# A change to a kernel

A Trainium2 kernel in Tile for eight cores. Each change is traced through the code before it is run; then its result is given, and at the end why.

## The inputs

From the reference program:

~~~python
kernel_name = 'mk_xattn_ffn_d1_seqx_r4_336b1c'
~~~

The reference program's inputs, by name, type and shape, before any split over the cores:

~~~text
x: bfloat16 [8, 256, 256]
ctx_1024: bfloat16 [8, 256, 256]
L0_xattn_W_q: bfloat16 [256, 256]
L0_xattn_W_k: bfloat16 [256, 256]
L0_xattn_W_v: bfloat16 [256, 256]
L0_xattn_b_v: bfloat16 [256]
L0_xattn_W_o: bfloat16 [256, 256]
L0_xattn_b_o: bfloat16 [256]
L0_ffn_wg: bfloat16 [256, 8]
L0_ffn_w1: bfloat16 [8, 256, 1024]
L0_ffn_b1: bfloat16 [8, 1024]
L0_ffn_w2: bfloat16 [8, 1024, 256]
L0_ffn_b2: bfloat16 [8, 256]
~~~

## The kernel

This version passes the check below.

~~~python
import contextlib
import numpy as np
import ml_dtypes
import concourse.bass as bass
from concourse import mybir
BF = mybir.dt.bfloat16
F32 = mybir.dt.float32
I32 = mybir.dt.int32
U32 = mybir.dt.uint32
ET = mybir.EngineType
ALU = mybir.AluOpType
ACT = mybir.ActivationFunctionType
AX = mybir.AxisListType
R8 = ("core_a", "core_b", "hbm")
NEG = -1.0e30
C_ID, C_KR, A_END = 0, 128, 130
C_N0, C_N1, C_T0, C_T1, C_US, C_ON, C_IO, C_E8, C_END = 0, 128, 256, 384, 512, 640, 768, 1280, 1288
def input_shard_spec():
    return {"x": (R8, None, None), "ctx_1024": (R8, None, None)}
def _tables():
    p = np.arange(128)[:, None]
    f = np.arange(128)[None, :]
    a = np.zeros((128, A_END), np.float32)
    a[:, C_ID:C_ID + 128] = p == f
    a[:, C_KR] = -(p[:, 0] % 32 == 16).astype(np.float32)
    c = np.zeros((128, C_END), np.float32)
    strict = np.where(f < p, 0.0, NEG)
    first = strict.copy()
    first[0, 0] = 0.0
    c[:, C_N0:C_N0 + 128] = first
    c[:, C_N1:C_N1 + 128] = strict
    c[:, C_T0:C_T0 + 128] = first.T
    c[:, C_T1:C_T1 + 128] = strict.T
    c[:, C_US:C_US + 128] = p < f
    c[:, C_ON:C_ON + 128] = 1.0
    c[:, C_IO:C_IO + 512] = np.arange(512)[None, :] - 256.0
    c[:, C_E8:C_E8 + 8] = np.arange(8)[None, :]
    rank = np.zeros((8, 128, 8), np.float32)
    for r in range(8):
        rank[r, :, :r] = 1.0
    bf = ml_dtypes.bfloat16
    return a.astype(bf), c.astype(bf), rank
def kernel(tc, ins, outs):
    nc = tc.nc
    out = outs[0]
    V, S, G, T = nc.vector, nc.scalar, nc.gpsimd, nc.tensor
    atab, ctab, rtab = _tables()
    atab = nc.inline_tensor(atab, "atab")
    ctab = nc.inline_tensor(ctab, "ctab")
    rtab = nc.inline_tensor(rtab, "rtab")
    with contextlib.ExitStack() as es:
        cp = es.enter_context(tc.tile_pool(name="consts", bufs=1))
        wp = es.enter_context(tc.tile_pool(name="weights", bufs=1))
        ap = es.enter_context(tc.tile_pool(name="acts", bufs=1))
        tp = es.enter_context(tc.tile_pool(name="tmp", bufs=2))
        ps1 = contextlib.ExitStack()
        ps = ps1.enter_context(tc.tile_pool(name="ps", bufs=1, space=bass.MemoryType.PSUM))
        def big(name, shape=(128, 1024), dt=F32):
            return ps.tile(list(shape), dt, tag="w", bufs=2, name=name)
        def ex(name, shape=(128, 512), dt=F32):
            return ps.tile(list(shape), dt, tag="e", bufs=2, name=name)
        def one(name, shape=(128, 512), dt=F32):
            return ps.tile(list(shape), dt, tag="q", bufs=2, name=name)
        S.preload_act_table_set("natural_log_exp_and_others")
        x_sb = ap.tile([128, 2, 256], BF, name="x_sb")
        c_sb = ap.tile([128, 2, 256], BF, name="c_sb")
        cta = cp.tile([128, A_END], BF, name="cta")
        ct = cp.tile([128, C_END], BF, name="ct")
        wraw = {n: wp.tile([128, 2, 256], BF, name="w" + n) for n in "qkvo"}
        ld = lambda n: ins["L0_xattn_W_" + n][:, :].rearrange("(k p) f -> p k f", p=128)
        rt = cp.tile([128, 8], F32, name="rt")
        brow = cp.tile([1, 2, 256], BF, name="brow")
        wg = wp.tile([128, 2, 8], BF, name="wg")
        b1raw = cp.tile([64, 128], BF, name="b1raw")
        b2sb = cp.tile([8, 256], BF, name="b2sb")
        nc.sync.dma_start(out=x_sb[:], in_=ins["x"][0].rearrange("(a p) d -> p a d", p=128))
        nc.scalar.dma_start(out=c_sb[:], in_=ins["ctx_1024"][0].rearrange("(a p) d -> p a d", p=128))
        nc.sync.dma_start(out=cta[:], in_=atab[:, :])
        nc.sync.dma_start(out=wraw["q"][:], in_=ld("q"))
        nc.sync.dma_start(out=wraw["k"][:], in_=ld("k"))
        nc.sync.dma_start(out=ct[:], in_=ctab[:, :])
        nc.sync.dma_start(out=wraw["v"][:], in_=ld("v"))
        nc.sync.dma_start(out=brow[:, 0, :], in_=ins["L0_xattn_b_v"][:].unsqueeze(0))
        nc.sync.dma_start(out=brow[:, 1, :], in_=ins["L0_xattn_b_o"][:].unsqueeze(0))
        nc.sync.dma_start(out=wraw["o"][:], in_=ld("o"))
        nc.sync.dma_start(out=wg[:], in_=ins["L0_ffn_wg"][:, :].rearrange("(k p) e -> p k e", p=128))
        pid = nc.sync.partition_id()
        nc.sync.dma_start(out=rt[:], in_=rtab[bass.ds(pid, 1), :, :].rearrange("o p r -> (o p) r"))
        nc.sync.dma_start(out=b1raw[:], in_=ins["L0_ffn_b1"][:, :].rearrange("e (t p) -> (e t) p", p=128))
        nc.sync.dma_start(out=b2sb[:], in_=ins["L0_ffn_b2"][:, :])
        w1, w2 = [], []
        for e in range(8):
            a = wp.tile([128, 2, 1024], BF, name=f"w1_{e}")
            b = wp.tile([128, 8, 256], BF, name=f"w2_{e}")
            nc.sync.dma_start(out=a[:], in_=ins["L0_ffn_w1"][e].rearrange("(k p) h -> p k h", p=128))
            nc.sync.dma_start(out=b[:], in_=ins["L0_ffn_w2"][e].rearrange("(k p) h -> p k h", p=128))
            w1.append(a)
            w2.append(b)
        ident = cta[:, C_ID:C_ID + 128]
        ones = ct[:, C_ON:C_ON + 128]
        ustrict = ct[:, C_US:C_US + 128]
        zz = cp.tile([128, 512], BF, name="zz")
        wqp = wp.tile([128, 2, 16, 32], BF, name="wqp")
        wkp = wp.tile([128, 2, 16, 32], BF, name="wkp")
        krow = cp.tile([128, 1], F32, name="krow")
        eps = cp.tile([128, 1], F32, name="eps")
        mpad = ap.tile([128, 2, 16, 32], BF, name="mpad")
        va = ap.tile([128, 2, 16, 17], BF, name="va")
        xn = ap.tile([128, 2, 256], BF, name="xn")
        cT = ap.tile([128, 2, 256], BF, name="cT")
        xT = ap.tile([128, 2, 256], BF, name="xT")
        kb = ap.tile([128, 4, 256], BF, name="kb")
        qb = ap.tile([128, 4, 256], BF, name="qb")
        qb2 = ap.tile([128, 4, 256], BF, name="qb2")
        pT = ap.tile([128, 3, 16, 128], BF, name="pT")
        mtmp = ap.tile([128, 2, 2, 2, 4], F32, name="mtmp")
        b1T = cp.tile([128, 64], F32, name="b1T")
        b2T = cp.tile([128, 2, 8], F32, name="b2T")
        wgc = wp.tile([128, 2, 8], F32, name="wgc")
        wgh = wp.tile([128, 2, 2, 8], BF, name="wgh")
        acc = ap.tile([128, 2, 256], F32, name="acc")
        accT = ap.tile([128, 2, 256], BF, name="accT")
        x2 = ap.tile([128, 2, 256], BF, name="x2")
        at = ap.tile([128, 2, 256], BF, name="at")
        aT = ap.tile([128, 2, 256], BF, name="aT")
        rden = ap.tile([128, 2, 16], F32, name="rden")
        mx = ap.tile([128, 2, 8], F32, name="mx")
        idx = ap.tile([128, 2, 8], U32, name="idx")
        rs2 = ap.tile([128, 2], F32, name="rs2")
        V.memset(zz[:], 0.0)
        V.memset(wqp[:], 0.0)
        V.memset(eps[:], 1e-5)
        G.memset(wkp[:], 0.0)
        G.memset(mpad[:], 0.0)
        G.memset(va[:, :, :, 16:17], 1.0)
        vcopy = lambda o, i: V.tensor_copy(out=o, in_=i)
        scopy = lambda o, i: S.copy(out=o, in_=i)
        def mask4(c):
            return ct[:, c:c + 128].unsqueeze(1).to_broadcast([128, 4, 128])
        def transp_t(w, src, t):
            for k in range(2):
                T.transpose(w[:, k, :], src[:, t, k * 128:(k + 1) * 128], ident)
        sched = tc.manual_schedule(engines={ET.PE, ET.DVE, ET.Activation})
        sched.__enter__()
        warm = big("warm")
        for i in range(8):
            T.matmul(warm[:, 0:512], lhsT=zz[:, 0:128], rhs=zz[:], start=True, stop=True)
        mv1 = tp.tile([128, 2, 2], F32, name="mv1")
        for t in range(2):
            st = tp.tile([128, 6], F32, name=f"st1{t}", tag="st")
            V.bn_stats(out=st[:], in_=x_sb[:, t, :])
            V.bn_aggr(out=mv1[:, t, :], in_=st[:])
        rs1 = tp.tile([128, 2], F32, name="rs1")
        S.activation(out=rs1[:], in_=mv1[:, :, 1], func=ACT.Ln, bias=eps[:])
        S.activation(out=rs1[:], in_=rs1[:], func=ACT.Exp, scale=-0.5)
        cps_ = [ex(f"tpc{t}", (128, 2, 128), BF) for t in range(2)]
        for t in range(2):
            transp_t(cps_[t], c_sb, t)
        for t in range(2):
            scopy(cT[:, :, t * 128:(t + 1) * 128], cps_[t][:])
        for t in range(2):
            V.tensor_scalar(out=xn[:, t, :], in0=x_sb[:, t, :], scalar1=mv1[:, t, 0:1], scalar2=rs1[:, t:t + 1], op0=ALU.subtract, op1=ALU.mult)
        V.tensor_copy(out=krow[:], in_=cta[:, C_KR:C_KR + 1])
        V.tensor_scalar(out=wqp[:, :, :, 0:16], in0=wraw["q"][:].rearrange("p k (h c) -> p k h c", c=16), scalar1=0.25, scalar2=None, op0=ALU.mult)
        S.copy(out=wkp[:, :, :, 0:16], in_=wraw["k"][:].rearrange("p k (h c) -> p k h c", c=16))
        xps_ = [ex(f"tpx{t}", (128, 2, 128), BF) for t in range(2)]
        for t in range(2):
            transp_t(xps_[t], xn, t)
            vcopy(xT[:, :, t * 128:(t + 1) * 128], xps_[t][:])
        qps = [one(f"qps{i}", (128, 2, 256)) for i in range(2)]
        kps = big("kps")
        for q in range(4):
            for k in range(2):
                T.matmul(kps[:, q * 256:(q + 1) * 256], lhsT=wkp[:, k, 4 * q:4 * q + 4, :].rearrange("p h c -> p (h c)"), rhs=cT[:, k, :], start=(k == 0), stop=(k == 1))
        for q in range(4):
            for k in range(2):
                T.matmul(qps[q // 2][:, q % 2, :], lhsT=wqp[:, k, 4 * q:4 * q + 4, :].rearrange("p h c -> p (h c)"), rhs=xT[:, k, :], start=(k == 0 and q % 2 == 0), stop=(k == 1), skip_group_check=True)
        for hf in range(2):
            S.activation(out=kb[:, 2 * hf:2 * hf + 2, :].rearrange("p q t -> p (q t)"), in_=kps[:, hf * 512:(hf + 1) * 512], func=ACT.Identity, bias=krow[:])
        for i in range(2):
            V.tensor_copy(out=qb[:, 2 * i:2 * i + 2, :], in_=qps[i][:])
        def vproj():
            vps = ex("vps", (128, 2, 256))
            for t in range(2):
                T.matmul(vps[:, t], lhsT=ones[0:1, :], rhs=brow[:, 0, :], start=True, stop=False)
                for k in range(2):
                    T.matmul(vps[:, t], lhsT=cT[:, k, t * 128:(t + 1) * 128], rhs=wraw["v"][:, k, :], start=False, stop=(k == 1))
            S.copy(out=va[:, :, :, 0:16], in_=vps[:].rearrange("p t (h c) -> p t h c", c=16))
        def sunit(nm, t, jt, jp, mask):
            sp = big(nm)
            for q in range(4):
                for j2 in range(2):
                    j = 2 * jp + j2
                    o = j2 * 512 + q * 128
                    T.matmul(sp[:, o:o + 128], lhsT=qb[32 * j:32 * j + 32, q, t * 128:(t + 1) * 128], rhs=kb[32 * j:32 * j + 32, q, jt * 128:(jt + 1) * 128], start=(q == 0 or mask is None), stop=(mask is None), skip_group_check=True)
            if mask is not None:
                for j2 in range(2):
                    T.matmul(sp[:, j2 * 512:(j2 + 1) * 512], lhsT=ident, rhs=mask4(mask), start=False, stop=True, skip_group_check=True)
            return sp
        def tunit(blk, kt, t, jp, mask):
            for j2 in range(2):
                j = 2 * jp + j2
                sp = ex(f"t{blk}_{j}")
                for q in range(4):
                    T.matmul(sp[:, q * 128:(q + 1) * 128], lhsT=kb[32 * j:32 * j + 32, q, kt * 128:(kt + 1) * 128], rhs=qb2[32 * j:32 * j + 32, q, t * 128:(t + 1) * 128], start=(q == 0 or mask is None), stop=(mask is None), skip_group_check=True)
                if mask is not None:
                    T.matmul(sp[:], lhsT=ident, rhs=mask4(mask), start=False, stop=True, skip_group_check=True)
                S.activation(out=pT[:, blk].rearrange("p (q j) i -> p j q i", j=4)[:, j], in_=sp[:].rearrange("p (q i) -> p q i", q=4), func=ACT.Exp)
        mx4 = mpad[:].rearrange("p t (q j) c -> p t j q c", j=4)
        def rmax(dst, sp):
            V.tensor_reduce(out=dst, in_=sp[:].rearrange("p (j q i) -> p j q i", j=2, q=4), axis=AX.X, op=ALU.max)
        def addmax(t, jp, eng):
            P = slice(64 * jp, 64 * jp + 64)
            for q in range(4):
                T.matmul(qps[q // 2][P, q % 2, t * 128:(t + 1) * 128], lhsT=mpad[:, t, 4 * q + 2 * jp:4 * q + 2 * jp + 2, :].rearrange("p h c -> p (h c)"), rhs=ident, start=False, stop=True, skip_group_check=True)
            for i in range(2):
                eng(qb2[P, 2 * i:2 * i + 2, t * 128:(t + 1) * 128], qps[i][P, :, t * 128:(t + 1) * 128])
        def max0(jp, sp):
            rmax(mx4[:, 0, 2 * jp:2 * jp + 2, :, 16], sp)
        def max1(jp, s0, s1):
            if s0 is not None:
                rmax(mtmp[:, jp, 0], s0)
            if s1 is not None:
                rmax(mtmp[:, jp, 1], s1)
                V.tensor_tensor(out=mx4[:, 1, 2 * jp:2 * jp + 2, :, 16], in0=mtmp[:, jp, 0], in1=mtmp[:, jp, 1], op=ALU.max)
        sc = sunit("sc", 0, 0, 0, C_N0)
        sa = sunit("sa", 1, 0, 0, None)
        max0(0, sc)
        vproj()
        max1(0, sa, None)
        sa2 = sunit("sa2", 1, 1, 0, C_N1)
        addmax(0, 0, scopy)
        tunit(0, 0, 0, 0, C_T0)
        max1(0, None, sa2)
        sb = sunit("sb", 1, 0, 1, None)
        max1(1, sb, None)
        addmax(1, 0, scopy)
        sb2 = sunit("sb2", 1, 1, 1, C_N1)
        tunit(1, 0, 1, 0, None)
        max1(1, None, sb2)
        sd = sunit("sd", 0, 0, 1, C_N0)
        tunit(2, 1, 1, 0, C_T1)
        max0(1, sd)
        addmax(1, 1, scopy)
        tunit(1, 0, 1, 1, None)
        tunit(2, 1, 1, 1, C_T1)
        addmax(0, 1, vcopy)
        tunit(0, 0, 0, 1, C_T0)
        def small_setup():
            wsum = big("wsum", (128, 8))
            for k in range(2):
                T.matmul(wsum[:], lhsT=ones, rhs=wg[:, k, :], start=(k == 0), stop=(k == 1))
            V.scalar_tensor_tensor(out=wgc[:], in0=wsum[:].unsqueeze(1).to_broadcast([128, 2, 8]), scalar=-1.0 / 256, in1=wg[:], op0=ALU.mult, op1=ALU.add)
            V.tensor_copy(out=wgh[:, 0], in_=wgc[:])
            V.tensor_tensor(out=wgh[:, 1], in0=wgc[:], in1=wgh[:, 0], op=ALU.subtract)
            bp = big("bp", (128, 64), BF)
            T.transpose(bp[:], b1raw[:], ident[0:64, 0:64])
            b2p = big("b2p", (128, 2, 8), BF)
            for m in range(2):
                T.transpose(b2p[:, m, :], b2sb[:, m * 128:(m + 1) * 128], ident[0:8, 0:8])
            V.tensor_copy(out=b1T[:], in_=bp[:])
            V.tensor_copy(out=b2T[:], in_=b2p[:])
        small_setup()
        avp = {}
        def av(t):
            a = avp[t] = one(f"avp{t}")
            for j in range(4):
                for q in range(4):
                    h = 4 * q + j
                    o = a[:, h * 17:h * 17 + 17]
                    if t == 0:
                        T.matmul(o, lhsT=pT[:, 0, h, :], rhs=va[:, 0, h, :], start=True, stop=True)
                    else:
                        T.matmul(o, lhsT=pT[:, 1, h, :], rhs=va[:, 0, h, :], start=True, stop=False)
                        T.matmul(o, lhsT=pT[:, 2, h, :], rhs=va[:, 1, h, :], start=False, stop=True)
        def norm(t):
            av4 = avp[t][:, 0:272].rearrange("p (h c) -> p h c", c=17)
            V.reciprocal(out=rden[:, t, :], in_=av4[:, :, 16])
            V.tensor_tensor(out=at[:, t].rearrange("p (h c) -> p h c", c=16), in0=av4[:, :, 0:16], in1=rden[:, t, :].unsqueeze(2).to_broadcast([128, 16, 16]), op=ALU.mult)
        def attT(t):
            w = ex(f"tpa{t}", (128, 2, 128), BF)
            transp_t(w, at, t)
            scopy(aT[:, :, t * 128:(t + 1) * 128], w[:])
        ow = {}
        def oproj(t):
            ts_ = slice(t * 128, (t + 1) * 128)
            w = ow[t] = big(f"ow{t}")
            for m in range(2):
                o = w[:, 512 + m * 128:512 + (m + 1) * 128]
                T.matmul(o, lhsT=x_sb[:, t, m * 128:(m + 1) * 128], rhs=ident, start=True, stop=False)
                T.matmul(o, lhsT=brow[:, 1, m * 128:(m + 1) * 128], rhs=ones[0:1, :], start=False, stop=False)
                for k in range(2):
                    T.matmul(o, lhsT=wraw["o"][:, k, m * 128:(m + 1) * 128], rhs=aT[:, k, ts_], start=False, stop=(k == 1))
            scopy(accT[:, :, ts_], w[:, 512:768].rearrange("p (m t) -> p m t", m=2))
            T.matmul(w[:, 0:256], lhsT=ones[0:1, :], rhs=brow[:, 1, :], start=True, stop=False)
            for k in range(2):
                T.matmul(w[:, 0:256], lhsT=aT[:, k, ts_], rhs=wraw["o"][:, k, :], start=False, stop=(k == 1))
            V.tensor_tensor(out=acc[:, t], in0=w[:, 0:256], in1=x_sb[:, t], op=ALU.add)
        def logits(t):
            lps = one(f"lps{t}", (128, 8))
            for i in range(4):
                k, hl = i % 2, i // 2
                T.matmul(lps[:], lhsT=accT[:, k, t * 128:(t + 1) * 128], rhs=wgh[:, hl, k, :], start=(i == 0), stop=(i == 3))
            V.max(out=mx[:, t, :], in_=lps[:])
            V.max_index(out=idx[:, t, :], in_max=mx[:, t, :], in_values=lps[:])
        mv2 = tp.tile([128, 2, 2], F32, name="mv2")
        def stats(t):
            st = tp.tile([128, 6], F32, name=f"st2{t}", tag="st")
            V.bn_stats(out=st[:], in_=acc[:, t])
            V.bn_aggr(out=mv2[:, t, :], in_=st[:])
            S.activation(out=rs2[:, t:t + 1], in_=mv2[:, t, 1:2], func=ACT.Ln, bias=eps[:])
            S.activation(out=rs2[:, t:t + 1], in_=rs2[:, t:t + 1], func=ACT.Exp, scale=-0.5)
        def norm2(t):
            V.tensor_scalar(out=x2[:, t], in0=acc[:, t], scalar1=mv2[:, t, 0:1], scalar2=rs2[:, t:t + 1], op0=ALU.subtract, op1=ALU.mult)
        av(1)
        norm(1)
        av(0)
        attT(1)
        norm(0)
        oproj(1)
        attT(0)
        logits(1)
        stats(1)
        oproj(0)
        norm2(1)
        logits(0)
        ps1.close()
        ps = es.enter_context(tc.tile_pool(name="ps2", bufs=1, space=bass.MemoryType.PSUM))
        def bank(name, tag, bufs, shape=(128, 2, 256), dt=F32):
            return ps.tile(list(shape), dt, tag=tag, bufs=bufs, name=name)
        e8 = ct[:, C_E8:C_E8 + 8].unsqueeze(1).unsqueeze(1).to_broadcast([128, 2, 2, 8])
        msk = ap.tile([128, 2, 2, 8], BF, name="msk")
        m12 = ap.tile([128, 2, 8], BF, name="m12")
        cum = ap.tile([128, 2, 2, 8], BF, name="cum")
        idf = ap.tile([128, 2, 2], F32, name="idf")
        V.tensor_copy(out=idf[:], in_=idx[:, :, 0:2].rearrange("p t k -> p k t"))
        i4 = idf[:].unsqueeze(3).to_broadcast([128, 2, 2, 8])
        V.tensor_tensor(out=msk[:], in0=e8, in1=i4, op=ALU.is_equal)
        V.tensor_tensor(out=m12[:], in0=msk[:, 0], in1=msk[:, 1], op=ALU.add)
        V.tensor_tensor(out=cum[:], in0=e8, in1=i4, op=ALU.is_gt)
        ra = bank("ra", "d", 2, (128, 512))
        cb = bank("cb", "d", 2, (128, 512))
        for k in range(2):
            T.matmul(ra[:, 0:16], lhsT=ustrict, rhs=msk[:, k].rearrange("p t e -> p (t e)"), start=(k == 0), stop=False, skip_group_check=True)
        for k in range(2):
            T.matmul(ra[:, 8:16], lhsT=ones, rhs=msk[:, k, 0, :], start=False, stop=(k == 1), skip_group_check=True)
        for t in range(2):
            T.matmul(cb[:, 0:8], lhsT=ones, rhs=m12[:, t, :], start=(t == 0), stop=(t == 1))
        for k in range(2):
            for t in range(2):
                T.matmul(cb[:, 8:16], lhsT=ones, rhs=cum[:, k, t, :], start=(k == 0 and t == 0), stop=(k == 1 and t == 1))
        for t in range(2):
            T.matmul(cb[:, 16:32], lhsT=ones, rhs=msk[:, :, t, :], start=(t == 0), stop=(t == 1))
        lq = ra[:, 16:48].rearrange("p (k t e) -> p k t e", k=2, t=2)
        T.matmul(ra[:, 16:48], lhsT=ustrict, rhs=msk[:].rearrange("p k t e -> p (k t e)"), start=True, stop=False, skip_group_check=True)
        T.matmul(lq[:, :, 1, :], lhsT=ones, rhs=msk[:, :, 0, :], start=False, stop=True, skip_group_check=True)
        lsel = ap.tile([128, 2, 8], F32, name="lsel")
        V.scalar_tensor_tensor(out=lsel[:], in0=m12[:], scalar=-256.0, in1=ra[:, 0:16].rearrange("p (t e) -> p t e", t=2), op0=ALU.mult, op1=ALU.add)
        pe_ = ap.tile([128, 2, 8, 256], BF, name="pe_")
        def onehot(e):
            for t in range(2):
                V.tensor_scalar(out=pe_[:, t, e, :], in0=ct[:, C_IO:C_IO + 256], scalar1=lsel[:, t, e:e + 1], scalar2=None, op0=ALU.is_equal)
        onehot(0)
        ni = ap.tile([1, 16], I32, name="ni")
        V.tensor_scalar(out=ni[:, 0:8], in0=cb[0:1, 0:8], scalar1=1.0, scalar2=None, op0=ALU.max)
        V.tensor_copy(out=ni[:, 8:16], in_=cb[0:1, 8:16])
        stats(0)
        norm2(0)
        offc = ap.tile([128, 24], F32, name="offc")
        V.tensor_copy(out=offc[:], in_=cb[:, 8:32])
        onehot(1)
        why = "counts and prefix sums of the 512 local assignments"
        for eng, et in ((T, ET.PE), (V, ET.DVE), (S, ET.Activation)):
            _, nv = nc.values_load_multi_w_load_instructions(ni[0:1, 0:8], [et], min_val=1, max_val=256, skip_runtime_bounds_check_because=why)
            for g in range(2):
                eng.move_shape([eng.shape_register(4 * g + i) for i in range(4)], [[(1, nv[4 * g + i])] for i in range(4)])
            if et != ET.PE:
                for g in range(2):
                    eng.move_shape([eng.shape_register(8 + 4 * g + i) for i in range(4)], [[(1, nv[4 * g + i]), (256, 2)] for i in range(4)])
        onehot(2)
        lp = ap.tile([128, 2, 2, 8], F32, name="lp")
        V.tensor_copy(out=lp[:], in_=lq)
        cnt = ap.tile([128, 16], F32, name="cnt")
        G.tensor_copy(out=cnt[:], in_=offc[:, 8:24])
        call = ap.tile([128, 8, 16], F32, name="call")
        with tc.collective(replica_groups=[list(range(8))], shared_outs=[call[:]], sems=1) as cc:
            (recv,) = cc.sems
            inc = cc.remote_dma_broadcast_einops(call[:], cnt[:], remote_sem=recv, repeat="R p f -> S p R f")
            cc.wait_inc(recv, inc, acquire=[call[:]])
        df = ap.tile([128, 2], F32, name="df")
        rr = ap.tile([128, 2, 2], F32, name="rr")
        g1 = ap.tile([128, 2, 2], F32, name="g1")
        prod = ap.tile([128, 2, 2, 2, 8], F32, name="prod")
        ro = ap.tile([128, 2, 8], F32, name="ro")
        slot = ap.tile([128, 2, 2, 2], F32, name="slot")
        cw = ap.tile([128, 8, 16], F32, name="cw")
        gk = ap.tile([128, 2, 2], F32, name="gk")
        gm = ap.tile([128, 2, 2, 512], BF, name="gm")
        G.tensor_tensor(out=df[:], in0=mx[:, :, 1], in1=mx[:, :, 0], op=ALU.subtract)
        G.tensor_tensor(out=df[:], in0=df[:], in1=rs2[:], op=ALU.mult)
        G.tensor_tensor(out=ro[:], in0=lsel[:], in1=offc[:, 0:8].unsqueeze(1).to_broadcast([128, 2, 8]), op=ALU.add)
        G.tensor_tensor(out=prod[:, 0], in0=msk[:], in1=ro[:].unsqueeze(1).to_broadcast([128, 2, 2, 8]), op=ALU.mult)
        def addtree(z, n):
            while n > 1:
                n //= 2
                G.tensor_tensor(out=z(0, n), in0=z(0, n), in1=z(n, 2 * n), op=ALU.add)
        addtree(lambda a, b: prod[:, 0, :, :, a:b], 8)
        G.tensor_tensor(out=cw[:], in0=call[:], in1=rt[:].unsqueeze(2).to_broadcast([128, 8, 16]), op=ALU.mult)
        G.tensor_tensor(out=cw[:, :, 8:16], in0=cw[:, :, 8:16], in1=call[:, :, 0:8], op=ALU.add)
        addtree(lambda a, b: cw[:, a:b], 8)
        G.tensor_tensor(out=prod[:, 1], in0=lp[:], in1=cw[:, 0].rearrange("p (k e) -> p k e", k=2).unsqueeze(2).to_broadcast([128, 2, 2, 8]), op=ALU.add)
        G.tensor_tensor(out=prod[:, 1], in0=prod[:, 1], in1=msk[:], op=ALU.mult)
        addtree(lambda a, b: prod[:, 1, :, :, a:b], 8)
        G.tensor_scalar(out=gk[:], in0=prod[:, 1, :, :, 0], scalar1=512.0, scalar2=None, op0=ALU.is_lt)
        def gates():
            S.activation(out=rr[:, 1, :], in_=df[:], func=ACT.Exp)
            V.tensor_scalar(out=rr[:, 0, :], in0=rr[:, 1, :], scalar1=1.0, scalar2=None, op0=ALU.add)
            V.reciprocal(out=g1[:, 0, :], in_=rr[:, 0, :])
            V.tensor_tensor(out=g1[:, 1, :], in0=g1[:, 0, :], in1=rr[:, 1, :], op=ALU.mult)
            G.tensor_tensor(out=gk[:], in0=gk[:], in1=g1[:], op=ALU.mult)
        def gmat(t, k):
            V.tensor_scalar(out=gm[:, t, k, :], in0=ct[:, C_IO:C_IO + 512], scalar1=prod[:, 0, k, t, 0:1], scalar2=gk[:, k, t:t + 1], op0=ALU.is_equal, op1=ALU.mult)
            if k:
                V.tensor_tensor(out=gm[:, t, 0], in0=gm[:, t, 0], in1=gm[:, t, 1], op=ALU.add)
        yy = [bank(f"y{i}", f"y{i}", 1) for i in range(2)]
        xd = ap.tile([128, 8, 2, 256], BF, name="xd")
        yT = ap.tile([128, 2, 768], BF, name="yT")
        hT = ap.tile([128, 2, 8, 256], BF, name="hT")
        r1 = lambda eng, a, e: a.shape_from_register(eng.shape_register(e))
        r2 = lambda eng, a, e: a.shape_from_register(eng.shape_register(8 + e))
        def dispatch(e):
            d = bank(f"d{e}", "d", 2)
            for m in range(2):
                for t in range(2):
                    T.matmul(r1(T, d[:, m], e), lhsT=x2[:, t, m * 128:(m + 1) * 128], rhs=r1(T, pe_[:, t, e], e), start=(t == 0), stop=(t == 1), skip_group_check=True)
            if e % 2:
                S.activation(out=r2(S, xd[:, e], e), in_=r2(S, d[:], e), func=ACT.Copy)
            else:
                V.tensor_copy(out=r2(V, xd[:, e], e), in_=r2(V, d[:], e))
        def layer1(e):
            for hp in range(4):
                h = bank(f"h{e}_{hp}", "h", 4)
                for j in range(2):
                    ht = 2 * hp + j
                    for k in range(2):
                        T.matmul(r1(T, h[:, j], e), lhsT=w1[e][:, k, ht * 128:(ht + 1) * 128], rhs=r1(T, xd[:, e, k], e), start=(k == 0), stop=(k == 1), skip_group_check=True)
                for j in range(2):
                    ht = 2 * hp + j
                    bias = b1T[:, e * 8 + ht:e * 8 + ht + 1]
                    if j:
                        S.activation(out=r1(S, hT[:, e % 2, ht], e), in_=r1(S, h[:, j], e), func=ACT.Relu, bias=bias)
                    else:
                        V.tensor_scalar(out=r1(V, hT[:, e % 2, ht], e), in0=r1(V, h[:, j], e), scalar1=bias, scalar2=0.0, op0=ALU.add, op1=ALU.max)
        def layer2(e):
            y = yy[e % 2]
            for m in range(2):
                for ht in range(8):
                    T.matmul(r1(T, y[:, m], e), lhsT=w2[e][:, ht, m * 128:(m + 1) * 128], rhs=r1(T, hT[:, e % 2, ht], e), start=(ht == 0), stop=(ht == 7), skip_group_check=True)
            for m in range(2):
                S.activation(out=yT[:, m, bass.ds(offv[e], 256)], in_=y[:, m], func=ACT.Identity, bias=b2T[:, m, e:e + 1])
        gT = ap.tile([128, 4, 256], BF, name="gT")
        def gtrans(t):
            for st in range(4):
                T.transpose(gp[:, st, t * 128:(t + 1) * 128], gm[:, t, 0, st * 128:(st + 1) * 128], ident)
        dispatch(0)
        dispatch(1)
        onehot(3)
        dispatch(2)
        for y in yy:
            T.matmul(y[:].rearrange("p a b -> p (a b)"), lhsT=zz[:, 0:128], rhs=zz[:], start=True, stop=True)
        layer1(0)
        onehot(4)
        _, offv = nc.values_load_multi_w_load_instructions(ni[0:1, 8:16], [ET.Activation], min_val=0, max_val=512, skip_runtime_bounds_check_because=why)
        for e in range(8):
            if e + 3 < 8:
                dispatch(e + 3)
            if e + 5 < 8:
                onehot(e + 5)
            if e == 1:
                gates()
            if 3 <= e < 7:
                gmat((e - 3) // 2, (e - 3) % 2)
            if e + 1 < 8:
                layer1(e + 1)
            layer2(e)
        gp = bank("gp", "d", 2, (128, 4, 256), BF)
        gtrans(0)
        gtrans(1)
        V.tensor_copy(out=gT[:], in_=gp[:])
        comb = bank("comb", "d", 2)
        ysl = ap.tile([128, 4, 256], BF, name="ysl")
        for st in range(4):
            yp = bank(f"yp{st}", "h", 4, (128, 256), BF)
            for m in range(2):
                T.transpose(yp[:, m * 128:(m + 1) * 128], yT[:, m, st * 128:(st + 1) * 128], ident)
            (scopy if st % 2 else vcopy)(ysl[:, st], yp[:])
        for st in range(4):
            for t in range(2):
                T.matmul(comb[:, t, :], lhsT=gT[:, st, t * 128:(t + 1) * 128], rhs=ysl[:, st], start=(st == 0 and t == 0), stop=(st == 3), skip_group_check=True)
        sched.__exit__(None, None, None)
        fin = ap.tile([128, 2, 256], BF, name="fin")
        every = ap.tile([128, 8, 512], BF, name="every")
        V.tensor_tensor(out=fin[:], in0=comb[:], in1=acc[:], op=ALU.add)
        with tc.collective(replica_groups=[list(range(8))], shared_outs=[every[:]], sems=1) as cc:
            (recv,) = cc.sems
            inc = cc.remote_dma_broadcast_einops(every[:], fin[:].rearrange("p t d -> p (t d)"), remote_sem=recv, repeat="R p f -> S p R f")
            cc.wait_inc(recv, inc, acquire=[every[:]])
        for r in range(8):
            (nc.sync if r % 2 else nc.scalar).dma_start(out=out[r].rearrange("(a p) d -> p a d", p=128), in_=every[:, r].rearrange("p (a d) -> p a d", a=2))
~~~

## The check

Each version is built for the chip and then run in the instruction-level simulator with its race detector on. The run must end, and the outputs must be finite and agree with the reference within bounds. A version can fail by a data race, a semaphore race, a deadlock, NaN or inf, wrong values, a read of memory that it has not written, or a refusal by the build. The simulator fills memory that was never written with NaN and refuses most reads of bytes that still belong to an earlier tile. Tile gives a tile its slot at its first write; tiles of one tag take their slots in the order in which the code first writes them, while other ready work may be reordered; a deadlock over slots is found when the kernel is built.

## Change 1, to the kernel above

~~~diff
--- before.py
+++ after.py
@@ -115,7 +115,6 @@
         pT = ap.tile([128, 3, 16, 128], BF, name="pT")
         mtmp = ap.tile([128, 2, 2, 2, 4], F32, name="mtmp")
         b1T = cp.tile([128, 64], F32, name="b1T")
-        b2T = cp.tile([128, 2, 8], F32, name="b2T")
         wgc = wp.tile([128, 2, 8], F32, name="wgc")
         wgh = wp.tile([128, 2, 2, 8], BF, name="wgh")
         acc = ap.tile([128, 2, 256], F32, name="acc")
@@ -255,11 +254,7 @@
             V.tensor_tensor(out=wgh[:, 1], in0=wgc[:], in1=wgh[:, 0], op=ALU.subtract)
             bp = big("bp", (128, 64), BF)
             T.transpose(bp[:], b1raw[:], ident[0:64, 0:64])
-            b2p = big("b2p", (128, 2, 8), BF)
-            for m in range(2):
-                T.transpose(b2p[:, m, :], b2sb[:, m * 128:(m + 1) * 128], ident[0:8, 0:8])
             V.tensor_copy(out=b1T[:], in_=bp[:])
-            V.tensor_copy(out=b2T[:], in_=b2p[:])
         small_setup()
         avp = {}
         def av(t):
@@ -284,18 +279,18 @@
         ow = {}
         def oproj(t):
             ts_ = slice(t * 128, (t + 1) * 128)
-            w = ow[t] = big(f"ow{t}")
+            w = ow[t] = big(f"ow{t}", (128, 2, 256))
+            ot = ex(f"ot{t}", (128, 2, 128))
             for m in range(2):
-                o = w[:, 512 + m * 128:512 + (m + 1) * 128]
-                T.matmul(o, lhsT=x_sb[:, t, m * 128:(m + 1) * 128], rhs=ident, start=True, stop=False)
-                T.matmul(o, lhsT=brow[:, 1, m * 128:(m + 1) * 128], rhs=ones[0:1, :], start=False, stop=False)
+                T.matmul(ot[:, m], lhsT=x_sb[:, t, m * 128:(m + 1) * 128], rhs=ident, start=True, stop=False)
+                T.matmul(ot[:, m], lhsT=brow[:, 1, m * 128:(m + 1) * 128], rhs=ones[0:1, :], start=False, stop=False)
                 for k in range(2):
-                    T.matmul(o, lhsT=wraw["o"][:, k, m * 128:(m + 1) * 128], rhs=aT[:, k, ts_], start=False, stop=(k == 1))
-            scopy(accT[:, :, ts_], w[:, 512:768].rearrange("p (m t) -> p m t", m=2))
-            T.matmul(w[:, 0:256], lhsT=ones[0:1, :], rhs=brow[:, 1, :], start=True, stop=False)
+                    T.matmul(ot[:, m], lhsT=wraw["o"][:, k, m * 128:(m + 1) * 128], rhs=aT[:, k, ts_], start=False, stop=(k == 1))
+            scopy(accT[:, :, ts_], ot[:])
+            T.matmul(w[:, 0], lhsT=ident, rhs=x_sb[:, t], start=True, stop=False)
+            T.matmul(w[:, 0], lhsT=ones[0:1, :], rhs=brow[:, 1, :], start=False, stop=False)
             for k in range(2):
-                T.matmul(w[:, 0:256], lhsT=aT[:, k, ts_], rhs=wraw["o"][:, k, :], start=False, stop=(k == 1))
-            V.tensor_tensor(out=acc[:, t], in0=w[:, 0:256], in1=x_sb[:, t], op=ALU.add)
+                T.matmul(w[:, 0], lhsT=aT[:, k, ts_], rhs=wraw["o"][:, k, :], start=False, stop=(k == 1))
         def logits(t):
             lps = one(f"lps{t}", (128, 8))
             for i in range(4):
@@ -306,12 +301,13 @@
         mv2 = tp.tile([128, 2, 2], F32, name="mv2")
         def stats(t):
             st = tp.tile([128, 6], F32, name=f"st2{t}", tag="st")
-            V.bn_stats(out=st[:], in_=acc[:, t])
+            V.bn_stats(out=st[:], in_=ow[t][:, 0])
             V.bn_aggr(out=mv2[:, t, :], in_=st[:])
             S.activation(out=rs2[:, t:t + 1], in_=mv2[:, t, 1:2], func=ACT.Ln, bias=eps[:])
             S.activation(out=rs2[:, t:t + 1], in_=rs2[:, t:t + 1], func=ACT.Exp, scale=-0.5)
+            scopy(acc[:, t], ow[t][:, 0])
         def norm2(t):
-            V.tensor_scalar(out=x2[:, t], in0=acc[:, t], scalar1=mv2[:, t, 0:1], scalar2=rs2[:, t:t + 1], op0=ALU.subtract, op1=ALU.mult)
+            V.tensor_scalar(out=x2[:, t], in0=ow[t][:, 0], scalar1=mv2[:, t, 0:1], scalar2=rs2[:, t:t + 1], op0=ALU.subtract, op1=ALU.mult)
         av(1)
         norm(1)
         av(0)
@@ -319,13 +315,12 @@
         norm(0)
         oproj(1)
         attT(0)
-        logits(1)
         stats(1)
         oproj(0)
+        logits(1)
+        stats(0)
+        logits(0)
         norm2(1)
-        logits(0)
-        ps1.close()
-        ps = es.enter_context(tc.tile_pool(name="ps2", bufs=1, space=bass.MemoryType.PSUM))
         def bank(name, tag, bufs, shape=(128, 2, 256), dt=F32):
             return ps.tile(list(shape), dt, tag=tag, bufs=bufs, name=name)
         e8 = ct[:, C_E8:C_E8 + 8].unsqueeze(1).unsqueeze(1).to_broadcast([128, 2, 2, 8])
@@ -338,8 +333,8 @@
         V.tensor_tensor(out=msk[:], in0=e8, in1=i4, op=ALU.is_equal)
         V.tensor_tensor(out=m12[:], in0=msk[:, 0], in1=msk[:, 1], op=ALU.add)
         V.tensor_tensor(out=cum[:], in0=e8, in1=i4, op=ALU.is_gt)
-        ra = bank("ra", "d", 2, (128, 512))
-        cb = bank("cb", "d", 2, (128, 512))
+        ra = one("ra")
+        cb = one("cb")
         for k in range(2):
             T.matmul(ra[:, 0:16], lhsT=ustrict, rhs=msk[:, k].rearrange("p t e -> p (t e)"), start=(k == 0), stop=False, skip_group_check=True)
         for k in range(2):
@@ -356,30 +351,35 @@
         T.matmul(lq[:, :, 1, :], lhsT=ones, rhs=msk[:, :, 0, :], start=False, stop=True, skip_group_check=True)
         lsel = ap.tile([128, 2, 8], F32, name="lsel")
         V.scalar_tensor_tensor(out=lsel[:], in0=m12[:], scalar=-256.0, in1=ra[:, 0:16].rearrange("p (t e) -> p t e", t=2), op0=ALU.mult, op1=ALU.add)
-        pe_ = ap.tile([128, 2, 8, 256], BF, name="pe_")
+        pe_ = [[ap.tile([128, 256], BF, name=f"pe{t}_{e}") for e in range(8)] for t in range(2)]
         def onehot(e):
             for t in range(2):
-                V.tensor_scalar(out=pe_[:, t, e, :], in0=ct[:, C_IO:C_IO + 256], scalar1=lsel[:, t, e:e + 1], scalar2=None, op0=ALU.is_equal)
+                V.tensor_scalar(out=pe_[t][e][:], in0=ct[:, C_IO:C_IO + 256], scalar1=lsel[:, t, e:e + 1], scalar2=None, op0=ALU.is_equal)
+        norm2(0)
         onehot(0)
         ni = ap.tile([1, 16], I32, name="ni")
         V.tensor_scalar(out=ni[:, 0:8], in0=cb[0:1, 0:8], scalar1=1.0, scalar2=None, op0=ALU.max)
         V.tensor_copy(out=ni[:, 8:16], in_=cb[0:1, 8:16])
-        stats(0)
-        norm2(0)
         offc = ap.tile([128, 24], F32, name="offc")
         V.tensor_copy(out=offc[:], in_=cb[:, 8:32])
         onehot(1)
         why = "counts and prefix sums of the 512 local assignments"
-        for eng, et in ((T, ET.PE), (V, ET.DVE), (S, ET.Activation)):
+        offv = None
+        for eng, et in ((T, ET.PE), (S, ET.Activation), (V, ET.DVE)):
             _, nv = nc.values_load_multi_w_load_instructions(ni[0:1, 0:8], [et], min_val=1, max_val=256, skip_runtime_bounds_check_because=why)
+            if et == ET.Activation:
+                _, offv = nc.values_load_multi_w_load_instructions(ni[0:1, 8:16], [et], min_val=0, max_val=512, skip_runtime_bounds_check_because=why)
             for g in range(2):
                 eng.move_shape([eng.shape_register(4 * g + i) for i in range(4)], [[(1, nv[4 * g + i])] for i in range(4)])
             if et != ET.PE:
                 for g in range(2):
                     eng.move_shape([eng.shape_register(8 + 4 * g + i) for i in range(4)], [[(1, nv[4 * g + i]), (256, 2)] for i in range(4)])
-        onehot(2)
         lp = ap.tile([128, 2, 2, 8], F32, name="lp")
         V.tensor_copy(out=lp[:], in_=lq)
+        onehot(2)
+        ps1.close()
+        ps = es.enter_context(tc.tile_pool(name="ps2", bufs=1, space=bass.MemoryType.PSUM))
+        yy = [bank(f"y{i}", f"y{i}", 1) for i in range(2)]
         cnt = ap.tile([128, 16], F32, name="cnt")
         G.tensor_copy(out=cnt[:], in_=offc[:, 8:24])
         call = ap.tile([128, 8, 16], F32, name="call")
@@ -396,6 +396,8 @@
         cw = ap.tile([128, 8, 16], F32, name="cw")
         gk = ap.tile([128, 2, 2], F32, name="gk")
         gm = ap.tile([128, 2, 2, 512], BF, name="gm")
+        gte = ap.tile([128, 2, 8], BF, name="gte")
+        gTe = ap.tile([8, 2, 128], BF, name="gTe")
         G.tensor_tensor(out=df[:], in0=mx[:, :, 1], in1=mx[:, :, 0], op=ALU.subtract)
         G.tensor_tensor(out=df[:], in0=df[:], in1=rs2[:], op=ALU.mult)
         G.tensor_tensor(out=ro[:], in0=lsel[:], in1=offc[:, 0:8].unsqueeze(1).to_broadcast([128, 2, 8]), op=ALU.add)
@@ -418,46 +420,42 @@
             V.reciprocal(out=g1[:, 0, :], in_=rr[:, 0, :])
             V.tensor_tensor(out=g1[:, 1, :], in0=g1[:, 0, :], in1=rr[:, 1, :], op=ALU.mult)
             G.tensor_tensor(out=gk[:], in0=gk[:], in1=g1[:], op=ALU.mult)
+            G.tensor_tensor(out=prod[:, 1], in0=msk[:], in1=gk[:].unsqueeze(3).to_broadcast([128, 2, 2, 8]), op=ALU.mult)
+            G.tensor_tensor(out=gte[:], in0=prod[:, 1, 0], in1=prod[:, 1, 1], op=ALU.add)
         def gmat(t, k):
             V.tensor_scalar(out=gm[:, t, k, :], in0=ct[:, C_IO:C_IO + 512], scalar1=prod[:, 0, k, t, 0:1], scalar2=gk[:, k, t:t + 1], op0=ALU.is_equal, op1=ALU.mult)
             if k:
                 V.tensor_tensor(out=gm[:, t, 0], in0=gm[:, t, 0], in1=gm[:, t, 1], op=ALU.add)
-        yy = [bank(f"y{i}", f"y{i}", 1) for i in range(2)]
-        xd = ap.tile([128, 8, 2, 256], BF, name="xd")
+        xd = [ap.tile([128, 2, 256], BF, name=f"xd{e}") for e in range(8)]
         yT = ap.tile([128, 2, 768], BF, name="yT")
-        hT = ap.tile([128, 2, 8, 256], BF, name="hT")
+        hT = [[ap.tile([128, 256], BF, name=f"hT{i}_{ht}") for ht in range(8)] for i in range(2)]
         r1 = lambda eng, a, e: a.shape_from_register(eng.shape_register(e))
         r2 = lambda eng, a, e: a.shape_from_register(eng.shape_register(8 + e))
         def dispatch(e):
             d = bank(f"d{e}", "d", 2)
             for m in range(2):
                 for t in range(2):
-                    T.matmul(r1(T, d[:, m], e), lhsT=x2[:, t, m * 128:(m + 1) * 128], rhs=r1(T, pe_[:, t, e], e), start=(t == 0), stop=(t == 1), skip_group_check=True)
+                    T.matmul(r1(T, d[:, m], e), lhsT=x2[:, t, m * 128:(m + 1) * 128], rhs=r1(T, pe_[t][e][:], e), start=(t == 0), stop=(t == 1), skip_group_check=True)
             if e % 2:
-                S.activation(out=r2(S, xd[:, e], e), in_=r2(S, d[:], e), func=ACT.Copy)
+                S.activation(out=r2(S, xd[e][:], e), in_=r2(S, d[:], e), func=ACT.Copy)
             else:
-                V.tensor_copy(out=r2(V, xd[:, e], e), in_=r2(V, d[:], e))
+                V.tensor_copy(out=r2(V, xd[e][:], e), in_=r2(V, d[:], e))
         def layer1(e):
-            for hp in range(4):
-                h = bank(f"h{e}_{hp}", "h", 4)
-                for j in range(2):
-                    ht = 2 * hp + j
-                    for k in range(2):
-                        T.matmul(r1(T, h[:, j], e), lhsT=w1[e][:, k, ht * 128:(ht + 1) * 128], rhs=r1(T, xd[:, e, k], e), start=(k == 0), stop=(k == 1), skip_group_check=True)
-                for j in range(2):
-                    ht = 2 * hp + j
-                    bias = b1T[:, e * 8 + ht:e * 8 + ht + 1]
-                    if j:
-                        S.activation(out=r1(S, hT[:, e % 2, ht], e), in_=r1(S, h[:, j], e), func=ACT.Relu, bias=bias)
-                    else:
-                        V.tensor_scalar(out=r1(V, hT[:, e % 2, ht], e), in0=r1(V, h[:, j], e), scalar1=bias, scalar2=0.0, op0=ALU.add, op1=ALU.max)
+            for ht in range(8):
+                h = bank(f"h{e}_{ht}", "h", 8, (128, 256))
+                for k in range(2):
+                    T.matmul(r1(T, h[:], e), lhsT=w1[e][:, k, ht * 128:(ht + 1) * 128], rhs=r1(T, xd[e][:, k], e), start=(k == 0), stop=(k == 1), skip_group_check=True)
+                bias = b1T[:, e * 8 + ht:e * 8 + ht + 1]
+                if ht % 2:
+                    S.activation(out=r1(S, hT[e % 2][ht][:], e), in_=r1(S, h[:], e), func=ACT.Relu, bias=bias)
+                else:
+                    V.tensor_scalar(out=r1(V, hT[e % 2][ht][:], e), in0=r1(V, h[:], e), scalar1=bias, scalar2=0.0, op0=ALU.add, op1=ALU.max)
         def layer2(e):
             y = yy[e % 2]
             for m in range(2):
                 for ht in range(8):
-                    T.matmul(r1(T, y[:, m], e), lhsT=w2[e][:, ht, m * 128:(m + 1) * 128], rhs=r1(T, hT[:, e % 2, ht], e), start=(ht == 0), stop=(ht == 7), skip_group_check=True)
-            for m in range(2):
-                S.activation(out=yT[:, m, bass.ds(offv[e], 256)], in_=y[:, m], func=ACT.Identity, bias=b2T[:, m, e:e + 1])
+                    T.matmul(r1(T, y[:, m], e), lhsT=w2[e][:, ht, m * 128:(m + 1) * 128], rhs=r1(T, hT[e % 2][ht][:], e), start=(ht == 0), stop=(ht == 7), skip_group_check=True)
+            S.activation(out=yT[:, :, bass.ds(offv[e], 256)], in_=y[:], func=ACT.Copy)
         gT = ap.tile([128, 4, 256], BF, name="gT")
         def gtrans(t):
             for st in range(4):
@@ -470,7 +468,6 @@
             T.matmul(y[:].rearrange("p a b -> p (a b)"), lhsT=zz[:, 0:128], rhs=zz[:], start=True, stop=True)
         layer1(0)
         onehot(4)
-        _, offv = nc.values_load_multi_w_load_instructions(ni[0:1, 8:16], [ET.Activation], min_val=0, max_val=512, skip_runtime_bounds_check_because=why)
         for e in range(8):
             if e + 3 < 8:
                 dispatch(e + 3)
@@ -486,24 +483,30 @@
         gp = bank("gp", "d", 2, (128, 4, 256), BF)
         gtrans(0)
         gtrans(1)
-        V.tensor_copy(out=gT[:], in_=gp[:])
-        comb = bank("comb", "d", 2)
+        vcopy(gT[:], gp[:])
+        gtp = bank("gtp", "h", 8, (8, 2, 128), BF)
+        for t in range(2):
+            T.transpose(gtp[:, t, :], gte[:, t, :], ident)
+        scopy(gTe[:], gtp[:])
         ysl = ap.tile([128, 4, 256], BF, name="ysl")
         for st in range(4):
-            yp = bank(f"yp{st}", "h", 4, (128, 256), BF)
+            yp = bank(f"yp{st}", "h", 8, (128, 256), BF)
             for m in range(2):
                 T.transpose(yp[:, m * 128:(m + 1) * 128], yT[:, m, st * 128:(st + 1) * 128], ident)
             (scopy if st % 2 else vcopy)(ysl[:, st], yp[:])
-        for st in range(4):
+        fin = [ap.tile([128, 256], BF, name=f"fin{t}") for t in range(2)]
+        every = [ap.tile([128, 8, 256], BF, name=f"every{t}") for t in range(2)]
+        for t in range(2):
+            comb = bank(f"comb{t}", "d", 2, (128, 256))
+            T.matmul(comb[:], lhsT=gTe[:, t, :], rhs=b2sb[:], start=True, stop=False)
+            for st in range(4):
+                T.matmul(comb[:], lhsT=gT[:, st, t * 128:(t + 1) * 128], rhs=ysl[:, st], start=False, stop=(st == 3))
+            V.tensor_tensor(out=fin[t][:], in0=comb[:], in1=acc[:, t], op=ALU.add)
+        sched.__exit__(None, None, None)
+        with tc.collective(replica_groups=[list(range(8))], shared_outs=[every[0][:], every[1][:]], sems=2) as cc:
+            incs = [cc.remote_dma_broadcast_einops(every[t][:], fin[t][:], remote_sem=cc.sems[t], repeat="R p f -> S p R f") for t in range(2)]
             for t in range(2):
-                T.matmul(comb[:, t, :], lhsT=gT[:, st, t * 128:(t + 1) * 128], rhs=ysl[:, st], start=(st == 0 and t == 0), stop=(st == 3), skip_group_check=True)
-        sched.__exit__(None, None, None)
-        fin = ap.tile([128, 2, 256], BF, name="fin")
-        every = ap.tile([128, 8, 512], BF, name="every")
-        V.tensor_tensor(out=fin[:], in0=comb[:], in1=acc[:], op=ALU.add)
-        with tc.collective(replica_groups=[list(range(8))], shared_outs=[every[:]], sems=1) as cc:
-            (recv,) = cc.sems
-            inc = cc.remote_dma_broadcast_einops(every[:], fin[:].rearrange("p t d -> p (t d)"), remote_sem=recv, repeat="R p f -> S p R f")
-            cc.wait_inc(recv, inc, acquire=[every[:]])
-        for r in range(8):
-            (nc.sync if r % 2 else nc.scalar).dma_start(out=out[r].rearrange("(a p) d -> p a d", p=128), in_=every[:, r].rearrange("p (a d) -> p a d", a=2))
+                cc.wait_inc(cc.sems[t], incs[t], acquire=[every[t][:]])
+        for t in range(2):
+            for h in range(2):
+                (nc.sync if h else nc.scalar).dma_start(out=out[4 * h:4 * h + 4, t * 128:(t + 1) * 128, :].rearrange("r p d -> p r d"), in_=every[t][:, 4 * h:4 * h + 4])
~~~

### Trace

**Step 1. The hunks, in order.**
- `b2T` is removed, along with `b2p` (tag "w"), its two transposes and its copy.
- `oproj`: the transposed half moves to a new tile `ot{t}` (tag "e"). `ow{t}` is now `(128, 2, 256)` in tag "w". The residual enters through `ident`, and the add into `acc` is gone.
- `stats`/`norm2` read `ow[t][:, 0]` in PSUM; ACT copies `acc[:, t]`.
- The call order around `logits`/`stats`/`norm2` changes, and `ps1.close()` moves down past the `lp` copy.
- `ra`, `cb` move from tag "d" of the second pool to tag "q" of the first.
- `pe_`, `xd`, `hT` become lists of tiles.
- The `offv` load moves into the register loop, with ACT before DVE.
- `yy` is made right after the second pool opens.
- New `gte`, `gTe`; `gates` gains two G operations.
- `layer1`: tag "h" becomes 8 buffers of `(128, 256)` F32.
- `layer2`: one ACT copy without bias.
- Tail: `gtp` and `yp` in tag "h" with 8 buffers, `comb0`/`comb1` in "d", `fin`/`every` split, two semaphores, four output DMAs.

**Step 2. First pool, slots.** Tag "w": `wsum`, `bp`, `ow1`, `ow0` over two slots. `ow1` takes the slot of `wsum`, last read by the `wgc` operation. `ow0` takes that of `bp`, freed by `V.tensor_copy(out=b1T[:], in_=bp[:])`. Both readers precede `av(1)` in the DVE stream.

Tag "e": the last score tiles are `t0_2`, `t0_3`, then `tpa1`, `ot1`, `tpa0`, `ot0`. `tpa0` waits for the `scopy` of `tpa1`, and `ot0` for `scopy(accT[:, :, ts_], ot[:])` of t=1. ACT issues both before anything that needs the new tiles.

Tag "q": `avp1`, `avp0`, `lps1`, `lps0`, `ra`, `cb`. `ra` waits for `V.max_index` of t=1 and `cb` for t=0, both earlier in the DVE stream than `idf`. No cycle appears.

**Step 3. Does the residual survive?** `T.matmul(w[:, 0], lhsT=ident, rhs=x_sb[:, t], start=True, stop=False)` gives x. The bias row and two `aT` products follow with `start=False`, and `w[:, 0]` spans 256 fp32 in one bank. No other group opens in that bank, since `ot` is a separate tile. The sum equals the old `acc`.

`stats` copies it with `scopy(acc[:, t], ow[t][:, 0])` before the final add reads `acc`. ACT and DVE reads of that bank must be kept apart; Tile serialises same-bank pairs of engines within one tensor. VectorE and ScalarE may read PSUM, so the new operands are legal.

**Step 4. Are `rs2` and `x2` ready?** `norm2(1)` follows `stats(1)`, and `norm2(0)` follows `stats(0)`, now printed before `onehot(0)`. `dispatch(0)` comes later, so both halves of `x2` are written. `ow1` and `ow0` occupy both "w" slots until then, and no later "w" tile asks for one.

**Step 5. Routing and registers.** `ra[:, 0:16]` is read for `lsel`, `cb` for `ni` and `offc`, and `lq` for `lp`, all before `ps1.close()`. `one` and `bank` look up `ps` when called, so `one("ra")` uses the first pool and the `yy` calls the second. `offv` is loaded before `layer2` uses it, from `ni[0:1, 8:16]`, written two lines above the loop. ACT now holds 16 loaded values at once; the register limit is not shown, so nothing rests on it.

**Step 6. The bias through the gate.** `prod[:, 1]` is overwritten after `gk` was taken from it; `gmat` reads only `prod[:, 0]`. The product has shape `[128, k, t, e]`, and the sum over k gives `gte[p, t, e]`. `gtp[:, t, :]` is the 8 × 128 transpose. `T.matmul(comb[:], lhsT=gTe[:, t, :], rhs=b2sb[:], start=True, stop=False)` contracts over 8 experts and yields gate times b2. Dropped assignments have `gk` = 0, as they have in `gm`. This equals the former bias inside `yT`.

**Step 7. `layer2` bytes.** `y[:]` is fully written by the `zz` matmuls before e=0, so columns past the count are finite. At most offset 512 the copy ends at 768, the size of `yT`. For e=0 the offset is 0; each later write starts at or before the end of the previous one, since a count is at most 256. The last write reaches at least 512, which is all the tail reads. This closes.

**Step 8. The tail.** `gp` takes one "d" slot, `comb0` the one of `d7`, and `comb1` that of `gp` after `vcopy(gT[:], gp[:])`. Each output DMA covers four ranks by 128 rows by 256, matching `every[t][:, 4 * h:4 * h + 4]`. Each broadcast has its own semaphore and its own wait, so no increment can satisfy the wrong wait.

**Step 9. Does the second PSUM pool fit?** The old pool held "d" 2 + "h" 4 + "y0" 1 + "y1" 1 = 8 tiles, each 2 × 256 × 4 = 2048 bytes at the tag's maximum. That is 8 banks, 16 KiB per partition, exactly full.

The new line is `h = bank(f"h{e}_{ht}", "h", 8, (128, 256))`. Its data is 256 × 4 = 1024 bytes. The largest tile under the tag is still 1024: `yp` is 512 and `gtp` is 2 × 128 × 2 = 512.

Summed by raw bytes the pool is 2 × 2048 + 8 × 1024 + 2 × 2048 = 16384, which would fit exactly. The question is whether two "h" slots can lie in one bank. Tile pads each PSUM tile to whole banks, and two live tiles never share a bank. A slot of "h" therefore costs 2048 bytes: 2 × 2048 + 8 × 2048 + 2 × 2048 = 24576 bytes, or 12 banks. The Trainium skill's PSUM page gives 8 banks of 2 KiB per partition, 16384 bytes.

**Step 10. Can the excess be avoided?** The first pool is closed before the second opens, so all 8 banks are available, yet 12 are wanted. No "h" request uses a smaller `bufs`: `layer1`, `gtp` and `yp` all pass 8. "y0", "y1" and "d" live beside "h" through the expert loop. The passing code offers no counterexample, because every tag in it has a maximum tile of a whole bank or two. The byte count matches 16 KiB only if halves of a bank are packed. That exact fit shows what the line assumes, and is the one reason for doubt.

**Step 11. Weighing.** The residual, bias, slot orders, `yT` coverage and collectives close. What remains is the "h" tag: 12 banks against 8, on every schedule and before any instruction runs. The forecast is a refusal by the build for lack of PSUM space. Should the allocator pack half-bank tiles, nothing else found here would stop the kernel.

Verdict before the run: the build refuses it (chance of passing: 30 in 100).

### Result

The version was refused by the build.

~~~text
ValueError: Not enough space for pool "ps2" with 24 kb per partition, max_allocated=0 in MemoryType.PSUM. There was 8 banks left
Pool allocated at kernel.py:425
~~~

## Trying a fix

Step 9 found this fault. The message's 24 kb for "ps2" is its 24576 bytes, 12 banks, and "8 banks left" is all of PSUM. With "d", "y0" and "y1" at four banks, "h" may have four, so all three requests need `bufs` 4.

~~~diff
--- before.py
+++ after.py
@@ -443,5 +443,5 @@
         def layer1(e):
             for ht in range(8):
-                h = bank(f"h{e}_{ht}", "h", 8, (128, 256))
+                h = bank(f"h{e}_{ht}", "h", 4, (128, 256))
                 for k in range(2):
                     T.matmul(r1(T, h[:], e), lhsT=w1[e][:, k, ht * 128:(ht + 1) * 128], rhs=r1(T, xd[e][:, k], e), start=(k == 0), stop=(k == 1), skip_group_check=True)
@@ -485,5 +485,5 @@
         gtrans(1)
         vcopy(gT[:], gp[:])
-        gtp = bank("gtp", "h", 8, (8, 2, 128), BF)
+        gtp = bank("gtp", "h", 4, (8, 2, 128), BF)
         for t in range(2):
             T.transpose(gtp[:, t, :], gte[:, t, :], ident)
@@ -491,5 +491,5 @@
         ysl = ap.tile([128, 4, 256], BF, name="ysl")
         for st in range(4):
-            yp = bank(f"yp{st}", "h", 8, (128, 256), BF)
+            yp = bank(f"yp{st}", "h", 4, (128, 256), BF)
             for m in range(2):
                 T.transpose(yp[:, m * 128:(m + 1) * 128], yT[:, m, st * 128:(st + 1) * 128], ident)
~~~

The second pool becomes 2 + 4 + 1 + 1 = 8 banks. Each `h` tile after the first four now needs a slot freed by the reader of an earlier tile of the tag, and so does `yp3`. These readers stand earlier in the code, so no cycle over slots arises. What remains is a fault the refusal hid: the 16 loaded values on ACT, or the two-semaphore collective. Neither shows a flaw in the code, so a pass is likely. Chance of passing: 82 in 100.

The patched version passed the check.

The run confirms that 8 banks suffice and that neither the 16 values loaded on ACT nor the collective with two semaphores stops the kernel; the patched version was not run on a chip. The patch cures the fault for the check. It keeps one tile per `ht` but gives up half of the intended `h` buffers. Pairing two halves in one bank, as before the change, would hold eight halves.

## Why change 1 failed

The rule that decides is Tile's: a PSUM slot is padded to whole banks, and two live tiles never share a bank. The size of a bank and their number come from the Trainium skill's PSUM page. Before the change, `h = bank(f"h{e}_{hp}", "h", 4)` filled each of its four banks with two 256-column halves, so the padding cost nothing.

On a chip. The build refuses this version, so no program exists and nothing reaches a chip.

The trace in hindsight. The forecast was right, for the right cause. Step 9 decided it, and its sum recounts correctly.

Step 5 is false in a detail that decides nothing: `ni[:, 8:16]` is written six lines above the register loop, not two, with the `offc` copy and `onehot(1)` between them.

The doubt of steps 10 and 11, that half-bank tiles might be packed, is settled by the message. Step 5 left the register limit open; the patched version keeps that load order and passed, so it was no obstacle. Step 11 named no second fault, and the run showed none.

To carry over. When a change alters the shape or the `bufs` of a PSUM tile, for example by splitting it into smaller ones, count each slot in whole 2 KiB banks, not in bytes of data, and compare the sum over all tags of the pools open at once with 8.
